# A change to a kernel

A Trainium2 kernel in raw Bass. Each change is traced through the code before it is run; then its result is given, and at the end why.

## The inputs

The reference program's inputs, by name, type and shape:

~~~text
x: float32 [4, 256, 128]
ctx_1024: float32 [4, 256, 128]
g_xattn: float32 [1]
g_ffn: float32 [1]
L0_xattn_wq: float32 [128, 128]
L0_xattn_bq: float32 [128]
L0_xattn_wk: float32 [128, 128]
L0_xattn_bk: float32 [128]
L0_xattn_wv: float32 [128, 128]
L0_xattn_bv: float32 [128]
L0_xattn_wo: float32 [128, 128]
L0_xattn_bo: float32 [128]
L0_xattn_pos_bias: float32 [256, 256]
L0_xattn_gamma: float32 [128]
L0_xattn_beta: float32 [128]
L0_xattn_w1: float32 [128, 512]
L0_xattn_b1: float32 [512]
L0_xattn_w2: float32 [512, 128]
L0_xattn_b2: float32 [128]
L0_ffn_w12: float32 [8, 512, 128]
L0_ffn_w3: float32 [8, 128, 256]
L0_ffn_gate_w: float32 [8, 128]
~~~

## The kernel

This version passes the check below. Parts that the changes do not touch are left out, as marked.

~~~python
from contextlib import ExitStack
import concourse.bass as bass
from concourse import mybir
from concourse.alu_op_type import AluOpType as ALU
F32 = mybir.dt.float32
F32R = mybir.dt.float32r
U32 = mybir.dt.uint32
ACT = mybir.ActivationFunctionType
AX = mybir.AxisListType
P = 128
B, T, D = 4, 256, 128
N = B * T
TILES = N // P
TPB = T // P
HID = 512
HCH = HID // P
E = 8
EH = 256
# ... lines 19 to 21 left out
HALVES = 2
HALF = N // HALVES
HT = TILES // HALVES
UPH = E * ECH
UNITS = HALVES * UPH
STEP_AT = {
    "x stats": (0, 1, 11, 17),
    "emb": (2, 5, 19, 27),
    "emb transposed": (4, 6, 24, 35),
    "keys and values": (7, 8, 30, 40),
    "key maximum": (10, 16, 31, 50),
    "query": (12, 21, 46, 58),
    "emb + bo": (37, 42, 45, 72),
    "x + beta": (38, 44, 57, 85),
    "ekv": (13, 25, 33, 55),
    "ek and ekv transposed": (15, 29, 48, 62),
    "aft": (22, 32, 52, 66),
    "y": (28, 49, 68, 70),
    "attention": (39, 51, 75, 81),
    "z1 stats": (54, 60, 76, 82),
    "n1": (59, 69, 78, 89),
    "a": (65, 77, 86, 92),
    "a + b2": (61, 73, 90, 112),
    "feed forward 0": (71, 83, 95, 99),
    "feed forward 1": (74, 84, 100, 108),
    "feed forward 2": (79, 91, 105, 115),
    "z2 stats": (87, 94, 109, 122),
    "z2 times gamma": (88, 97, 116, 132),
    "x1": (93, 102, 120, 139),
    "xf": (96, 104, 138, 151),
    "xf transposed": (101, 107, 152, 166),
    "xf low": (106, 114, 163, 168),
    "scores": (111, 174),
    "top 2": (118, 188),
# ... lines 56 to 62 stand in the diff
         + [205, 207, 209, 213, 222, 227, 230, 231, 235, 238, 242, 246, 251, 264, 268, 270])
HID_AT = ([123, 125, 135, 136, 142, 145, 150, 158, 162, 176, 178, 182, 187, 189, 200, 201]
          + [208, 211, 218, 219, 225, 229, 233, 237, 240, 244, 248, 254, 262, 265, 273, 274])
SPLIT_AT = ([126, 130, 137, 143, 147, 149, 160, 165, 169, 180, 185, 186, 195, 196, 203, 206]
            + [214, 217, 224, 226, 234, 236, 245, 247, 253, 257, 259, 260, 269, 272, 276, 278])
OUT_AT = ([131, 146, 154, 156, 159, 164, 171, 173, 184, 190, 191, 197, 199, 202, 210, 216]
          + [221, 223, 228, 232, 241, 249, 250, 252, 256, 261, 266, 267, 275, 277, 279, 281])
SUM_AT = [153, 161, 170, 175, 194, 204, 212, 220, 239, 243, 255, 258, 263, 271, 280, 282]
HID_SLOTS = 4
WARM_UPS = 5
def steps():
    timed = [(at, name, i) for name, ats in STEP_AT.items() for i, at in enumerate(ats)]
    timed += [(at, name, None) for name, at in WEIGHTS_AT.items()]
    for name, ats in (("weights high", HI_AT), ("weights low", LO_AT), ("unit in", IN_AT), ("hidden", HID_AT),
                      ("hidden split", SPLIT_AT), ("unit out", OUT_AT), ("expert sum", SUM_AT)):
        timed += [(at, name, i) for i, at in enumerate(ats)]
    return [(name, i) for _, name, i in sorted(timed, key=lambda t: t[0])]
STEPS = steps()
MAIN = [0, 2, 4, 5]
AUX = [1, 3, 4, 5]
# ... lines 83 to 93 stand in the diff
def build(nc, x_in, ctx_in, ident_in, cols_in, rows_in, pos_in, wa_in, w1_in, w2_in, gate_in, experts_in, out):
    with ExitStack() as stack:
        def sb(name, shape, dt=F32):
            return stack.enter_context(nc.sbuf_tensor(name, shape, dt))
        def sem(name):
            return stack.enter_context(nc.semaphore(name))
        x = sb("x", [P, TILES, D])
        cx = sb("cx", [P, TILES, D])
        ident = sb("ident", [P, P])
        cols = sb("cols", [P, N_COLS])
        rows = sb("rows", [P, N_ROWS, D])
        pos = sb("pos", [P, TPB, T])
        gate = sb("gate", [P, E])
        raw = sb("raw", [P, RAW_SLOTS, EXPERT_COLS])
        wa, w1, w2 = sb("wa", [P, 4, D]), sb("w1", [P, HID]), sb("w2", [P, HCH, D])
        ewT = sb("ewT", [P, TPB, T])
        ex_hi, ex_lo = sb("ex_hi", [P, E, EXPERT_COLS], F32R), sb("ex_lo", [P, E, EXPERT_COLS], F32R)
        wmax, wneg = sb("wmax", [P, TPB]), sb("wneg", [P, TPB])
        st = sb("st", [P, 4, TILES, 6])
        mv = sb("mv", [P, 4, TILES, 2])
# ... lines 114 to 135 stand in the diff
        topi = sb("topi", [P, HT, 8], U32)
        topf = sb("topf", [P, HT, 2])
        gap, tgap = sb("gap", [P, HT]), sb("tgap", [P, HT])
        pw = sb("pw", [P, 2, HT])
        chosen = sb("chosen", [P, 2, HT, E])
        probs = sb("probs", [P, HT, E])
        pT = sb("pT", [E, HALF])
        pall = sb("pall", [P, E, HALF])
        p_dram = nc.dram_tensor("p_dram", (HALVES, E, HALF), F32, kind="Internal").ap()
# ... lines 145 to 147 left out
        acc = sb("acc", [P, N])
        bank = [stack.enter_context(nc.psum_tensor(f"bank{i}", [P, 512], F32)) for i in range(8)]
        ld_x = [sem(f"ld_x{b}") for b in range(B)]
        ld_cx = [sem(f"ld_cx{h}") for h in range(HALVES)]
        ld_ident, ld_cols, ld_rows = sem("ld_ident"), sem("ld_cols"), sem("ld_rows")
        ld_pos, ld_gate, ld_wa, ld_w1, ld_w2 = sem("ld_pos"), sem("ld_gate"), sem("ld_wa"), sem("ld_w1"), sem("ld_w2")
        ld_raw = [sem(f"ld_raw{s}") for s in range(RAW_SLOTS)]
        p_out, out_done = sem("p_out"), sem("out_done")
        p_back = [sem(f"p_back{e}") for e in range(E)]
# ... lines 157 to 170 stand in the diff
        xf_done, xfTlo_done = sem("xf_done"), sem("xfTlo_done")
        sc_done, top_done, topi_done, topf_done = sem("sc_done"), sem("top_done"), sem("topi_done"), sem("topf_done")
        gap_done, pw_done, is_done, chosen_done = sem("gap_done"), sem("pw_done"), sem("is_done"), sem("chosen_done")
        probs_done, pT_done = sem("probs_done"), sem("pT_done")
        last_lo_done = sem("last_lo_done")
# ... lines 176 to 188 stand in the diff
        h1_ready, h2_ready, y_ready = sem("h1_ready"), sem("h2_ready"), sem("y_ready")
        def parts(u):
            return (slice(0, T), slice(T, HALF)) if u == UNITS - 1 else (slice(0, HALF),)
        def y_bank(v, part):
            return bank[H1_BANK[(UNITS - ECH) % 2] if part else Y_BANK[v % 2]]
        def tok(b):
            return slice(TPB * b, TPB * b + TPB)
        def f32(ap):
            return ap.bitcast(F32)
        block = stack.enter_context(nc.Block())
        @block.sync
        def _(sp):
            sp.dma_start(x[:, tok(0), :], x_in[:, tok(0), :]).then_inc(ld_x[0], 16)
            sp.dma_start(x[:, tok(1), :], x_in[:, tok(1), :]).then_inc(ld_x[1], 16)
            sp.dma_start(cx[:, 0:HT, :], ctx_in[:, 0:HT, :]).then_inc(ld_cx[0], 16)
            sp.dma_start(wa[:, :, :], wa_in).then_inc(ld_wa, 16)
            for b in (2, 3):
                sp.dma_start(x[:, tok(b), :], x_in[:, tok(b), :]).then_inc(ld_x[b], 16)
            sp.dma_start(cx[:, HT:TILES, :], ctx_in[:, HT:TILES, :]).then_inc(ld_cx[1], 16)
            sp.dma_start(w1[:, :], w1_in).then_inc(ld_w1, 16)
            sp.dma_start(w2[:, :, :], w2_in).then_inc(ld_w2, 16)
            for e in range(E):
# ... lines 211 to 213 left out
            for h in range(HALVES):
# ... lines 215 to 217 left out
                for e in range(E):
# ... lines 219 to 221 left out
            sp.wait_ge(acc_done, E * HALVES)
            sp.dma_start(out[:, HALF:HALF + T], acc[:, HALF:HALF + T]).then_inc(out_done, 16)
            sp.wait_ge(acc_done, E * HALVES + 1)
            sp.dma_start(out[:, HALF + T:N], acc[:, HALF + T:N]).then_inc(out_done, 16)
            sp.wait_ge(out_done, 16 * 3)
        @block.gpsimd
        def _(pool):
            def inv_std(norm, b):
                pool.wait_ge(ve_done[norm], b + 1)
                pool.tensor_tensor(rstd[:, norm, tok(b)], ve[:, norm, tok(b)], mhalf[:, :],
                                   ALU.pow).then_inc(rstd_done[norm], 1)
            def split_low(e, part):
                cut = (slice(0, 2 * EH), slice(2 * EH, EXPERT_COLS))[part]
                pool.wait_ge(whi_done, e + 1)
                pool.tensor_tensor(ex_lo[:, e, cut], raw[:, e % RAW_SLOTS, cut], f32(ex_hi[:, e, cut]),
                                   ALU.subtract).then_inc(wlo_done, 1)
            def x_with_beta(b):
                pool.wait_ge(pre_done, 2)
                pool.wait_ge(xn_done, TPB * (b + 1))
# ... lines 241 to 261 stand in the diff
                if u >= HID_SLOTS:
                    pool.wait_ge(y_ready, u - HID_SLOTS + 1)
                pool.tensor_tensor(hid_lo[:, s, :], hid[:, s, :], f32(hid_hi[:, s, :]),
                                   ALU.subtract).then_inc(hidlo_done, 1)
            pool.memset(mhalf[:, :], -0.5).then_inc(half_set, 1)
            pool.wait_ge(half_set, 1)
# ... lines 268 to 279 stand in the diff
                    inv_std(2, i)
                if step == "x1":
                    inv_std(3, i)
                if step == "weights low":
# ... lines 284 to 286 left out
                if step == "band":
# ... lines 288 to 297 left out
                if step == "exp":
                    pool.wait_ge(ld_rows, 16)
                    pool.wait_ge(gates_done, 2)
                    pool.tensor_scalar(tgamma[:, :], rows[:, R_GAMMA, :], tx[:, 0:1], None,
# ... lines 302 to 309 stand in the diff
            def stats(norm, b, src):
                for i in range(TPB):
                    t = TPB * b + i
                    dve.bn_stats(st[:, norm, t, :], src[:, i, :]).then_inc(st_done[norm], 1)
                for i in range(TPB):
                    t = TPB * b + i
                    dve.wait_ge(st_done[norm], t + 1)
                    dve.bn_aggr(mv[:, norm, t, :], st[:, norm, t, :]).then_inc(mv_done[norm], 1)
                dve.wait_ge(mv_done[norm], TPB * (b + 1))
                dve.tensor_scalar(ve[:, norm, tok(b)], mv[:, norm, tok(b), 1], EPS, None,
                                  ALU.add).then_inc(ve_done[norm], 1)
# ... lines 321 to 324 left out
            def shift_of(norm, b):
                dve.wait_ge(rstd_done[norm], b + 1)
                dve.scalar_tensor_tensor(out=shift[:, norm, tok(b)], in0=mv[:, norm, tok(b), 0], scalar=-1.0,
                                         in1=rstd[:, norm, tok(b)], op0=ALU.mult,
                                         op1=ALU.mult).then_inc(shift_done[norm], 1)
            def ln_x_plus_ctx(b):
                dve.wait_ge(rstd_done[0], b + 1)
                for i in range(TPB):
                    t = TPB * b + i
                    dve.tensor_scalar(emb[:, t, :], x[:, t, :], mean(0, t), inv(0, t),
                                      ALU.subtract, ALU.mult).then_inc(xn_done, 1)
                if b % 2 == 0:
                    dve.wait_ge(ld_cx[b // 2], 16)
                dve.wait_ge(xn_done, TPB * (b + 1))
                dve.tensor_tensor(emb[:, tok(b), :], emb[:, tok(b), :], cx[:, tok(b), :],
# ... lines 340 to 352 stand in the diff
                                         scalar=cols[:, C_BV:C_BV + 1], in1=ekT[:, b, :],
                                         op0=ALU.add, op1=ALU.mult).then_inc(ekv_done, 1)
            def aft_out(b):
                dve.wait_ge(aft_ready, b + 1)
                dve.scalar_tensor_tensor(out=y[:, b, :], in0=eq[:, b, :], scalar=1.0, in1=bank[MAIN[b]][:, T:2 * T],
                                         op0=ALU.add, op1=ALU.mult).then_inc(den_done, 1)
                dve.wait_ge(den_done, b + 1)
                for i in range(TPB):
                    cut = slice(P * i, P * i + P)
                    dve.reciprocal(y[:, b, cut], y[:, b, cut]).then_inc(rden_done, 1)
                    dve.wait_ge(rden_done, TPB * b + i + 1)
                    dve.tensor_tensor(y[:, b, cut], y[:, b, cut], bank[MAIN[b]][:, cut], ALU.mult).then_inc(y_done, 1)
            def tiles_in(psum):
                return psum[:, 0:T].rearrange("p (i d) -> p i d", i=TPB)
            def centred_z2_times_gamma(b):
                dve.wait_ge(mv_done[2], TPB * (b + 1))
                if b == 0:
# ... lines 370 to 376 stand in the diff
                dve.wait_ge(rstd_done[2], b + 1)
                dve.wait_ge(xtb_done, b + 1)
                for i in range(TPB):
                    t = TPB * b + i
                    dve.wait_ge(n2g_done, t + 1)
                    dve.scalar_tensor_tensor(out=x[:, t, :], in0=ab[:, b, i, :], scalar=inv(2, t),
                                             in1=x[:, t, :], op0=ALU.mult, op1=ALU.add).then_inc(x1_done, 1)
                dve.wait_ge(x1_done, TPB * (b + 1))
# ... lines 385 to 392 stand in the diff
                dve.tensor_copy(sc[:, :, :], bank[SCORE_BANK[h]][:, 0:HT * E].rearrange("p (t e) -> p t e", e=E)) \
                   .then_inc(sc_done, 1)
                dve.wait_ge(sc_done, h + 1)
                for t in range(HT):
                    dve.max(top[:, t, :], sc[:, t, :]).then_inc(top_done, 1)
                for t in range(HT):
                    dve.wait_ge(top_done, HT * h + t + 1)
                    dve.max_index(topi[:, t, :], top[:, t, :], sc[:, t, :]).then_inc(topi_done, 1)
                dve.tensor_tensor(gap[:, :], top[:, :, 0], top[:, :, 1], ALU.subtract).then_inc(gap_done, 1)
# ... lines 402 to 404 left out
                for k in range(2):
                    dve.tensor_tensor(chosen[:, k, :, :],
                                      cols[:, C_IOTA:C_IOTA + E].unsqueeze(1).broadcast_to([P, HT, E]),
                                      topf[:, :, k:k + 1].broadcast_to([P, HT, E]),
                                      ALU.is_equal).then_inc(is_done, 1)
            def route(h):
                dve.wait_ge(tgap_done, h + 1)
                for k, slope in ((0, halftf), (1, neghalftf)):
                    dve.tensor_scalar(pw[:, k, :], tgap[:, :], slope[:, 0:1], halftf[:, 0:1],
                                      ALU.mult, ALU.add).then_inc(pw_done, 1)
                for k in range(2):
                    dve.wait_ge(is_done, 2 * h + k + 1)
                    dve.wait_ge(pw_done, 2 * h + k + 1)
                    dve.tensor_tensor(chosen[:, k, :, :], chosen[:, k, :, :],
                                      pw[:, k, :].unsqueeze(2).broadcast_to([P, HT, E]),
                                      ALU.mult).then_inc(chosen_done, 1)
                dve.wait_ge(chosen_done, 2 * (h + 1))
                dve.tensor_tensor(probs[:, :, :], chosen[:, 0, :, :], chosen[:, 1, :, :],
                                  ALU.add).then_inc(probs_done, 1)
            def copy_pT(h):
# ... lines 425 to 427 left out
                dve.tensor_copy(pT[:, :], bank[PT_BANK[h]][0:E, :]).then_inc(pT_done, 1)
            def hidden(u):
                dve.wait_ge(h2_ready, u + 1)
                for i, cut in enumerate(parts(u)):
                    dve.wait_ge(silu_done, u + i + 1)
                    dve.tensor_tensor(hid[:, u % HID_SLOTS, cut], hid[:, u % HID_SLOTS, cut],
                                      bank[H2_BANK[u % 2]][:, cut], ALU.mult).then_inc(hid_done, 1)
            def last_hidden_low():
                s = (UNITS - 1) % HID_SLOTS
                for i, cut in enumerate(parts(UNITS - 1)):
                    dve.wait_ge(hidhi_done, UNITS + i)
                    dve.tensor_tensor(hid_lo[:, s, cut], hid[:, s, cut], f32(hid_hi[:, s, cut]),
                                      ALU.subtract).then_inc(last_lo_done, 1)
            def add_expert(v):
                h, e = divmod(v, E)
                dve.wait_ge(p_back[e], 16 * (h + 1))
                for i, cut in enumerate(parts(ECH * v + ECH - 1)):
                    dve.wait_ge(y_ready, ECH * (v + 1) + i)
                    dve.tensor_tensor(pall[:, e, cut], pall[:, e, cut], y_bank(v, i)[:, cut],
                                      ALU.mult).then_inc(yp_done, 1)
                    if e == 0:
                        dve.wait_ge(x1T_done, 2 * (h + 1))
# ... lines 450 to 452 left out
                    tokens = slice(HALF * h + cut.start, HALF * h + cut.stop)
                    dve.tensor_tensor(acc[:, tokens], acc[:, tokens], pall[:, e, cut], ALU.add).then_inc(acc_done, 1)
            for step, i in STEPS:
                if step == "x stats":
                    dve.wait_ge(ld_x[i], 16)
                    stats(0, i, x[:, tok(i), :])
                if step == "emb":
                    ln_x_plus_ctx(i)
                if step == "key maximum":
                    key_max(i)
                if step == "ekv":
                    key_times_value(i)
                if step == "y":
# ... lines 466 to 485 stand in the diff
                    gated_x1(i)
                if step == "xf":
# ... lines 488 to 493 stand in the diff
                    route(i)
                if step == "probs transposed":
# ... lines 496 to 502 left out
                if step == "exp":
                    for r in range(TPB):
                        dve.wait_ge(band_done, TPB + r + 1)
                        dve.tensor_reduce(wmax[:, r:r + 1], pos[:, r, :], AX.X, ALU.max).then_inc(wmax_done, 1)
                    dve.wait_ge(wmax_done, TPB)
                    dve.tensor_scalar(wneg[:, :], wmax[:, :], -1.0, None, ALU.mult).then_inc(wneg_done, 1)
                    dve.wait_ge(ld_cols, 16)
                    dve.tensor_scalar(negbq[:, :], cols[:, C_BQ:C_BQ + 1], -1.0, None, ALU.mult).then_inc(consts_done, 1)
                    dve.wait_ge(gates_done, 2)
                    dve.tensor_scalar(halftf[:, :], tf[:, :], 0.5, None, ALU.mult).then_inc(consts_done, 1)
                    dve.tensor_scalar(neghalftf[:, :], tf[:, :], -0.5, None, ALU.mult).then_inc(consts_done, 1)
        @block.scalar
        def _(act):
            act.dma_start(ident[:, :], ident_in).then_inc(ld_ident, 16)
            act.dma_start(cols[:, :], cols_in).then_inc(ld_cols, 16)
            act.dma_start(pos[:, :, :], pos_in).then_inc(ld_pos, 16)
            act.dma_start(rows[:, :, :], rows_in).then_inc(ld_rows, 16)
            act.dma_start(gate[:, :], gate_in).then_inc(ld_gate, 16)
            def copy(dst, src):
                return act.activation(dst, src, ACT.Copy)
            def split_high(e):
                act.wait_ge(ld_raw[e % RAW_SLOTS], 16 * (e // RAW_SLOTS + 1))
                copy(ex_hi[:, e, :], raw[:, e % RAW_SLOTS, :]).then_inc(whi_done, 1)
            def normalize(norm, b, dst, src, done):
                act.wait_ge(shift_done[norm], b + 1)
                for i in range(TPB):
                    t = TPB * b + i
                    act.activation(dst(i), src(i), ACT.Identity, bias=shift[:, norm, t:t + 1],
                                   scale=rstd[:, norm, t:t + 1]).then_inc(done, 1)
# ... lines 532 to 537 stand in the diff
                               bias=kbias[:, b:b + 1]).then_inc(ek_done, 1)
            def exp_query(b):
                if b == 0:
                    act.wait_ge(consts_done, 1)
                act.wait_ge(q_ready, b + 1)
                act.activation(eq[:, b, :], bank[MAIN[b]][:, 0:T], ACT.Exp, bias=negbq[:, 0:1],
                               scale=-1.0).then_inc(eq_done, 1)
            def copy_kv(b):
                act.wait_ge(kvT_ready, b + 1)
                copy(kv[:, b, :, :, :].rearrange("p i k d -> p (i k d)"),
                     bank[AUX[b]][:, :]).then_inc(kv_done, 1)
            def a_transposed(b):
                act.wait_ge(n1T_ready, b + 1)
                act.activation(aT[:, b, :], bank[MAIN[b]][:, T:2 * T], ACT.Identity, bias=cols[:, C_BETA:C_BETA + 1],
                               scale=cols[:, C_GAMMA:C_GAMMA + 1]).then_inc(aT_done, 1)
            def relu(b, s):
                act.wait_ge(ff1_ready[b], s + 1)
                for c in range(2):
                    act.activation(hr[:, b, 2 * s + c, :], bank[[AUX, MAIN][s][b]][:, T * c:T * c + T], ACT.Relu,
                                   bias=cols[:, C_B1 + 2 * s + c:C_B1 + 2 * s + c + 1]).then_inc(hr_done[b], 1)
# ... lines 558 to 564 stand in the diff
                if u >= HID_SLOTS:
                    act.wait_ge(hidlo_done, u - HID_SLOTS + 1)
                for cut in parts(u):
                    act.activation(hid[:, u % HID_SLOTS, cut], bank[H1_BANK[u % 2]][:, cut],
                                   ACT.Silu).then_inc(silu_done, 1)
            def hidden_high(u):
                if u >= HID_SLOTS:
                    act.wait_ge(y_ready, u - HID_SLOTS + 1)
                for i, cut in enumerate(parts(u)):
                    act.wait_ge(hid_done, u + i + 1)
# ... lines 575 to 585 stand in the diff
                    exp_query(i)
                if step == "ek and ekv transposed":
                    copy_kv(i)
                if step == "a":
                    a_transposed(i)
                if step == "feed forward 0":
                    relu(i, 0)
                if step == "feed forward 1":
                    relu(i, 1)
                if step == "xf transposed":
                    xfT_high(i)
                if step == "top 2":
                    act.wait_ge(gap_done, i + 1)
                    act.activation(tgap[:, :], gap[:, :], ACT.Tanh, scale=0.5).then_inc(tgap_done, 1)
# ... lines 600 to 605 left out
                if step == "band":
                    act.wait_ge(ld_cols, 16)
                    act.activation(tx[:, :], cols[:, C_GX:C_GX + 1], ACT.Tanh).then_inc(gates_done, 1)
                    act.activation(tf[:, :], cols[:, C_GF:C_GF + 1], ACT.Tanh).then_inc(gates_done, 1)
                if step == "exp":
                    act.wait_ge(wneg_done, 1)
                    for r in range(TPB):
                        act.activation(pos[:, r, :], pos[:, r, :], ACT.Exp, bias=wneg[:, r:r + 1]).then_inc(ew_done, 1)
                if step == "ew":
                    act.wait_ge(ewT_ready, 1)
                    copy(ewT[:, :, :].rearrange("p i t -> p (i t)"), bank[EW_BANK][:, :]).then_inc(ewT_done, 1)
            act.wait_ge(acc_done, E)
            act.dma_start(out[:, 0:HALF], acc[:, 0:HALF]).then_inc(out_done, 16)
        @block.tensor
        def _(pe):
            def product(dst, w_hi, w_lo, m_hi, m_lo, first=True, last=True):
                pe.matmul(dst, w_hi, m_hi, start=first, stop=False)
                pe.matmul(dst, w_hi, m_lo, start=False, stop=False)
                return pe.matmul(dst, w_lo, m_hi, start=False, stop=last)
            def transpose_emb(b):
                pe.wait_ge(emb_done, b + 1)
                for i in range(TPB):
                    mm = pe.transpose(bank[MAIN[b]][:, P * i:P * i + P], emb[:, TPB * b + i, :], ident[:, :])
                mm.then_inc(embT_ready, 1)
            def project(dst, w, b):
                return pe.matmul(dst, wa[:, w, :], embT[:, b, :], start=True, stop=True)
            def keys_values(b):
                if b == 0:
                    pe.wait_ge(ld_wa, 16)
                pe.wait_ge(embT_done, b + 1)
                project(bank[AUX[b]][:, 0:T], WK, b)
                project(bank[AUX[b]][:, T:2 * T], WV, b).then_inc(kv_ready, 1)
            def queries(b):
                if AUX[b] == MAIN[b]:
                    pe.wait_ge(ekv_done, b + 1)
                project(bank[MAIN[b]][:, 0:T], WQ, b).then_inc(q_ready, 1)
            def kvT(b):
                pe.wait_ge(ekv_done, b + 1)
                if AUX[b] == MAIN[b]:
                    pe.wait_ge(eq_done, b + 1)
                for i in range(TPB):
                    for k, src in enumerate((ekvT, ekT)):
                        mm = pe.transpose(bank[AUX[b]][:, P * (2 * i + k):P * (2 * i + k + 1)],
                                          src[:, b, P * i:P * i + P], ident[:, :])
                mm.then_inc(kvT_ready, 1)
            def aft(b):
# ... lines 652 to 655 left out
                for k in (1, 0):
                    for i in range(TPB):
                        mm = pe.matmul(bank[MAIN[b]][:, T * k:T * k + T], kv[:, b, i, k, :], ewT[:, i, :],
# ... lines 659 to 668 stand in the diff
                for i in range(TPB):
                    mm = pe.transpose(bank[MAIN[b]][:, T + P * i:T + P * i + P], n1[:, b, i, :], ident[:, :])
                mm.then_inc(n1T_ready, 1)
            def ff1(b, s):
                if s == 0:
                    if b == 0:
                        pe.wait_ge(ld_w1, 16)
                    pe.wait_ge(aT_done, b + 1)
                elif AUX[b] == MAIN[b]:
                    pe.wait_ge(hr_done[b], HCH // 2)
                for c in range(2):
                    cut = slice(P * (2 * s + c), P * (2 * s + c) + P)
                    mm = pe.matmul(bank[[AUX, MAIN][s][b]][:, T * c:T * c + T], w1[:, cut], aT[:, b, :],
                                   start=True, stop=True)
                mm.then_inc(ff1_ready[b], 1)
            def ff2(b):
# ... lines 685 to 694 stand in the diff
                for i in range(TPB):
                    pe.transpose(bank[AUX[b]][:, T + P * i:T + P * i + P], x[:, TPB * b + i, :], ident[:, :])
                for i in range(TPB):
                    mm = pe.transpose(bank[MAIN[b]][:, P * i:P * i + P], xf[:, b, i, :], ident[:, :])
# ... lines 699 to 712 stand in the diff
                for t in range(HT):
                    mm = pe.transpose(bank[PT_BANK[h]][0:E, P * t:P * t + P], probs[:, t, :], ident[:, :])
                mm.then_inc(pT_ready, 1)
            def expert_in(u):
                h, e, c = u // UPH, u % UPH // ECH, u % ECH
                pe.wait_ge(wlo_done, 2 * e + 1)
                pe.wait_ge(xfTlo_done, 2 * (h + 1))
                pe.wait_ge(x1T_done, 2 * (h + 1))
                tokens = slice(HALF * h, HALF * h + HALF)
                for part, (banks, freed, ready) in enumerate(((H1_BANK, silu_done, h1_ready),
# ... lines 723 to 725 left out
                    cut = slice(EH * part + P * c, EH * part + P * c + P)
                    product(bank[banks[u % 2]][:, :], ex_hi[:, e, cut], ex_lo[:, e, cut],
                            xfT_hi[:, tokens], xfT_lo[:, tokens]).then_inc(ready, 1)
            def expert_out(u):
# ... lines 730 to 735 left out
                cut = slice(2 * EH + D * c, 2 * EH + D * c + D)
                if u < UNITS - 1:
                    pe.wait_ge(hidlo_done, u + 1)
                for i, tokens in enumerate(parts(u + ECH - 1 - c)):
                    if u == UNITS - 1:
                        pe.wait_ge(last_lo_done, i + 1)
                    mm = product(y_bank(v, i)[:, tokens], ex_hi[:, e, cut], ex_lo[:, e, cut],
                                 hid_hi[:, u % HID_SLOTS, tokens], hid_lo[:, u % HID_SLOTS, tokens],
                                 first=(c == 0), last=(c == ECH - 1))
                    if u == UNITS - 1 or i + 1 == len(parts(u + ECH - 1 - c)):
                        mm.then_inc(y_ready, 1)
# ... lines 747 to 750 left out
            for step, i in STEPS:
# ... lines 752 to 771 left out
                if step == "xf transposed":
                    xf_x1_T(i)
                if step == "scores":
                    scores(i)
                if step == "probs transposed":
# ... lines 777 to 781 left out
                if step == "exp":
                    pe.wait_ge(ew_done, TPB)
                    for k in range(TPB):
                        for r in range(TPB):
                            mm = pe.transpose(bank[EW_BANK][:, T * k + P * r:T * k + P * r + P],
                                              pos[:, r, P * k:P * k + P], ident[:, :])
                    mm.then_inc(ewT_ready, 1)
def kernel(**inputs):
    import numpy as np
# ... lines 791 to 793 left out
    g = {k: np.asarray(v) for k, v in inputs.items()}
    a = {k[len("L0_xattn_"):]: v for k, v in g.items() if k.startswith("L0_xattn_")}
    f = {k[len("L0_ffn_"):]: v for k, v in g.items() if k.startswith("L0_ffn_")}
    def token_rows(v):
        return v.reshape(TILES, P, D).transpose(1, 0, 2)
# ... lines 799 to 807 stand in the diff
        "x_in": token_rows(g["x"]),
        "ctx_in": token_rows(g["ctx_1024"]),
        "ident_in": np.eye(P, dtype=np.float32),
        "cols_in": cols,
        "rows_in": rows,
        "pos_in": a["pos_bias"].reshape(TPB, P, T).transpose(1, 0, 2),
        "wa_in": np.stack([a[n] for n in ("wq", "wk", "wv", "wo")], axis=1),
        "w1_in": a["w1"],
        "w2_in": a["w2"].reshape(HCH, P, D).transpose(1, 0, 2),
# ... lines 817 to 820 left out
    feeds = {k: np.ascontiguousarray(v) for k, v in feeds.items()}
    aps = [nc.dram_tensor(k, v.shape, mb.dt.from_np(v.dtype), kind="ExternalInput").ap() for k, v in feeds.items()]
    out = nc.dram_tensor("out", (P, N), mb.dt.float32, kind="ExternalOutput").ap()
    build(nc, *aps, out)
    done = run_bass_kernel_spmd(nc, [feeds], core_ids=[0])
    return done.results[0]["out"].T.reshape(B, T, D)
~~~

## The check

Each version is built for the chip and then run in the instruction-level simulator with its race detector on. The run must end, and the outputs must be finite and agree with the reference within bounds. A version can fail by a data race, a semaphore race, a deadlock, NaN or inf, wrong values, a read of memory that it has not written, or a refusal by the build. The simulator fills memory that was never written with NaN and refuses most reads of bytes that still belong to an earlier tile.

## Change 1, to the kernel above

~~~diff
--- before.py
+++ after.py
@@ -56,7 +56,7 @@
     "route": (134, 193),
     "probs transposed": (140, 215),
 }
-WEIGHTS_AT = {"band": 3, "exp": 9, "ew": 14}
+WEIGHTS_AT = {"band": 3, "exp": 9, "ew": 14, "gate low": 22.5}
 HI_AT = [18, 23, 26, 41, 64, 67, 113, 124]
 LO_AT = [20, 34, 36, 43, 47, 53, 56, 63, 80, 98, 103, 110, 117, 129, 133, 172]
 IN_AT = ([119, 121, 127, 128, 141, 144, 148, 155, 157, 167, 177, 179, 181, 183, 192, 198]
@@ -83,11 +83,11 @@
 H1_BANK, H2_BANK, Y_BANK = [0, 1], [2, 3], [6, 7]
 EW_BANK = 7
 SCORE_BANK, PT_BANK = [7, 4], [7, 5]
-C_BQ, C_BK, C_BV, C_GAMMA, C_BETA, C_B1 = 0, 1, 2, 3, 4, 5
+C_BQ, C_BK, C_BV, C_GAMMA, C_BETA, C_BO, C_B2, C_B1 = 0, 1, 2, 3, 4, 5, 6, 7
 C_GX = C_B1 + HCH
 C_GF, C_IOTA = C_GX + 1, C_GX + 2
 N_COLS = C_IOTA + E
-R_GAMMA, R_BETA, R_BO, R_B2, N_ROWS = 0, 1, 2, 3, 4
+R_GAMMA, R_BETA, N_ROWS = 0, 1, 2
 WQ, WK, WV, WO = 0, 1, 2, 3
 RAW_SLOTS = 4
 EXPERT_COLS = 2 * EH + ECH * D
@@ -114,22 +114,22 @@
         ve = sb("ve", [P, 4, TILES])
         rstd, shift = sb("rstd", [P, 4, TILES]), sb("shift", [P, 4, TILES])
         mhalf = sb("mhalf", [P, TPB])
-        kmax, kneg, kbias = sb("kmax", [P, B]), sb("kneg", [P, B]), sb("kbias", [P, B])
+        kneg, kbias = sb("kneg", [P, B]), sb("kbias", [P, B])
         negbq = sb("negbq", [P, 1])
         tx, tf = sb("tx", [P, 1]), sb("tf", [P, 1])
         halftf, neghalftf = sb("halftf", [P, 1]), sb("neghalftf", [P, 1])
         tgamma, tbeta = sb("tgamma", [P, D]), sb("tbeta", [P, D])
         emb = sb("emb", [P, TILES, D])
-        embT = sb("embT", [P, B, T])
+        embT, embT_bo = sb("embT", [P, B, T]), sb("embT_bo", [P, B, T])
         ekT, ekvT, eq = sb("ekT", [P, B, T]), sb("ekvT", [P, B, T]), sb("eq", [P, B, T])
         kv = sb("kv", [P, B, TPB, 2, D])
         y = sb("y", [P, B, T])
         n1 = sb("n1", [P, B, TPB, D])
-        aT = sb("aT", [P, B, T])
+        aT, aT_b2 = sb("aT", [P, B, T]), sb("aT_b2", [P, B, T])
         ab = sb("ab", [P, B, TPB, D])
         hr = sb("hr", [P, B, HCH, T])
         xf = sb("xf", [P, B, TPB, D])
-        xfT = sb("xfT", [P, N])
+        gate_hi, gate_lo = sb("gate_hi", [P, E], F32R), sb("gate_lo", [P, E], F32R)
         xfT_hi, xfT_lo = sb("xfT_hi", [P, N], F32R), sb("xfT_lo", [P, N], F32R)
         sc = sb("sc", [P, HT, E])
         top = sb("top", [P, HT, 8])
@@ -157,14 +157,14 @@
         half_set, band_done, pre_done, wlo_done = sem("half_set"), sem("band_done"), sem("pre_done"), sem("wlo_done")
         rstd_done = [sem(f"rstd{k}_done") for k in range(4)]
         shift_done = [sem(f"shift{k}_done") for k in range(4)]
-        hidlo_done, xtb_done, embb_done = sem("hidlo_done"), sem("xtb_done"), sem("embb_done")
+        hidlo_done, xtb_done = sem("hidlo_done"), sem("xtb_done")
         consts_done, zeros_done = sem("consts_done"), sem("zeros_done")
         wmax_done, wneg_done = sem("wmax_done"), sem("wneg_done")
         st_done = [sem(f"st{k}_done") for k in range(4)]
         mv_done = [sem(f"mv{k}_done") for k in range(4)]
         ve_done = [sem(f"ve{k}_done") for k in range(4)]
         xn_done, emb_done = sem("xn_done"), sem("emb_done")
-        kmax_done, kneg_done, kbias_done, ekv_done = sem("kmax_done"), sem("kneg_done"), sem("kbias_done"), sem("ekv_done")
+        kneg_done, kbias_done, ekv_done = sem("kneg_done"), sem("kbias_done"), sem("ekv_done")
         den_done, rden_done, y_done = sem("den_done"), sem("rden_done"), sem("y_done")
         n1_done = sem("n1_done")
         n2g_done, x1_done = sem("n2g_done"), sem("x1_done")
@@ -176,13 +176,13 @@
         hid_done, yp_done, acc_done = sem("hid_done"), sem("yp_done"), sem("acc_done")
         gates_done, ew_done, ewT_done, whi_done = sem("gates_done"), sem("ew_done"), sem("ewT_done"), sem("whi_done")
         embT_done, ek_done, eq_done, kv_done = sem("embT_done"), sem("ek_done"), sem("eq_done"), sem("kv_done")
-        aT_done = sem("aT_done")
+        aT_done, embTbo_done, aTb2_done = sem("aT_done"), sem("embTbo_done"), sem("aTb2_done")
         hr_done, ff1_ready = [sem(f"hr{b}_done") for b in range(B)], [sem(f"ff1_{b}_ready") for b in range(B)]
-        xfT_done, xfThi_done, x1T_done, tgap_done = sem("xfT_done"), sem("xfThi_done"), sem("x1T_done"), sem("tgap_done")
+        xfThi_done, x1T_done, tgap_done = sem("xfThi_done"), sem("x1T_done"), sem("tgap_done")
+        gatehi_done, gatelo_done = sem("gatehi_done"), sem("gatelo_done")
         silu_done, hidhi_done = sem("silu_done"), sem("hidhi_done")
         ewT_ready, embT_ready, kv_ready, q_ready = sem("ewT_ready"), sem("embT_ready"), sem("kv_ready"), sem("q_ready")
         kvT_ready, aft_ready, attn_ready = sem("kvT_ready"), sem("aft_ready"), sem("attn_ready")
-        z1_done, z2_done, ag_done, ab_done = sem("z1_done"), sem("z2_done"), sem("ag_done"), sem("ab_done")
         n1T_ready, ff2_ready = sem("n1T_ready"), sem("ff2_ready")
         xfT_ready = sem("xfT_ready")
         sc_ready, pT_ready = sem("sc_ready"), sem("pT_ready")
@@ -241,21 +241,6 @@
                 pool.tensor_tensor(x[:, tok(b), :], x[:, tok(b), :],
                                    tbeta[:, :].unsqueeze(1).broadcast_to([P, TPB, D]),
                                    ALU.add).then_inc(xtb_done, 1)
-            def emb_plus_bo(b):
-                pool.wait_ge(embT_ready, b + 1)
-                pool.tensor_tensor(emb[:, tok(b), :], emb[:, tok(b), :],
-                                   rows[:, R_BO, :].unsqueeze(1).broadcast_to([P, TPB, D]),
-                                   ALU.add).then_inc(embb_done, 1)
-            def a_plus_b2(b):
-                pool.wait_ge(n1_done, TPB * (b + 1))
-                pool.tensor_tensor(ab[:, b, :, :], n1[:, b, :, :],
-                                   rows[:, R_GAMMA, :].unsqueeze(1).broadcast_to([P, TPB, D]),
-                                   ALU.mult).then_inc(ag_done, 1)
-                pool.wait_ge(ag_done, b + 1)
-                pool.wait_ge(pre_done, 3)
-                pool.tensor_tensor(ab[:, b, :, :], ab[:, b, :, :],
-                                   rows[:, R_B2, :].unsqueeze(1).broadcast_to([P, TPB, D]),
-                                   ALU.add).then_inc(ab_done, 1)
             def hidden_low(u):
                 pool.wait_ge(hidhi_done, u + 1)
                 s = u % HID_SLOTS
@@ -268,12 +253,8 @@
             for step, i in STEPS:
                 if step == "x stats":
                     inv_std(0, i)
-                if step == "emb + bo":
-                    emb_plus_bo(i)
                 if step == "x + beta":
                     x_with_beta(i)
-                if step == "a + b2":
-                    a_plus_b2(i)
                 if step == "z1 stats":
                     inv_std(1, i)
                 if step == "z2 stats":
@@ -302,8 +283,6 @@
                                        ALU.mult).then_inc(pre_done, 1)
                     pool.tensor_scalar(tbeta[:, :], rows[:, R_BETA, :], tx[:, 0:1], None,
                                        ALU.mult).then_inc(pre_done, 1)
-                    pool.tensor_tensor(rows[:, R_B2, :], rows[:, R_B2, :], rows[:, R_BETA, :],
-                                       ALU.add).then_inc(pre_done, 1)
         @block.vector
         def _(dve):
             dve.memset(zeros[:, :], 0.0).then_inc(zeros_done, 1)
@@ -340,13 +319,12 @@
                                   ALU.add).then_inc(emb_done, 1)
             def key_max(b):
                 dve.wait_ge(kv_ready, b + 1)
-                dve.tensor_reduce(kmax[:, b:b + 1], bank[AUX[b]][:, 0:T], AX.X, ALU.max).then_inc(kmax_done, 1)
-                dve.wait_ge(kmax_done, b + 1)
-                dve.tensor_scalar(kneg[:, b:b + 1], kmax[:, b:b + 1], cols[:, C_BK:C_BK + 1], -1.0,
-                                  ALU.add, ALU.mult).then_inc(kneg_done, 1)
+                dve.tensor_reduce(kneg[:, b:b + 1], bank[AUX[b]][:, 0:T], AX.X, ALU.max,
+                                  negate=True).then_inc(kneg_done, 1)
                 dve.wait_ge(kneg_done, b + 1)
-                dve.tensor_scalar(kbias[:, b:b + 1], kneg[:, b:b + 1], cols[:, C_BK:C_BK + 1], None,
-                                  ALU.add).then_inc(kbias_done, 1)
+                dve.scalar_tensor_tensor(out=kbias[:, b:b + 1], in0=kneg[:, b:b + 1], scalar=cols[:, C_BK:C_BK + 1],
+                                         in1=cols[:, C_BK:C_BK + 1], op0=ALU.subtract,
+                                         op1=ALU.add).then_inc(kbias_done, 1)
             def key_times_value(b):
                 dve.wait_ge(ek_done, b + 1)
                 dve.scalar_tensor_tensor(out=ekvT[:, b, :], in0=bank[AUX[b]][:, T:2 * T],
@@ -370,7 +348,7 @@
                     dve.wait_ge(pre_done, 2)
                 for i in range(TPB):
                     t = TPB * b + i
-                    dve.scalar_tensor_tensor(out=ab[:, b, i, :], in0=ab[:, b, i, :],
+                    dve.scalar_tensor_tensor(out=ab[:, b, i, :], in0=tiles_in(bank[AUX[b]])[:, i, :],
                                              scalar=mean(2, t),
                                              in1=tgamma[:, :], op0=ALU.subtract, op1=ALU.mult).then_inc(n2g_done, 1)
             def gated_x1(b):
@@ -385,8 +363,7 @@
                 stats(3, b, x[:, tok(b), :])
             def xfT_low(b):
                 dve.wait_ge(xfThi_done, b + 1)
-                dve.wait_ge(xfT_done, b + 1)
-                dve.tensor_tensor(xfT_lo[:, T * b:T * b + T], xfT[:, T * b:T * b + T],
+                dve.tensor_tensor(xfT_lo[:, T * b:T * b + T], bank[MAIN[b]][:, 0:T],
                                   f32(xfT_hi[:, T * b:T * b + T]), ALU.subtract).then_inc(xfTlo_done, 1)
             def pick_top2(h):
                 dve.wait_ge(sc_ready, h + 1)
@@ -466,20 +443,12 @@
                     aft_out(i)
                 if step == "z1 stats":
                     dve.wait_ge(attn_ready, i + 1)
-                    dve.wait_ge(embb_done, i + 1)
-                    dve.tensor_tensor(n1[:, i, :, :], tiles_in(bank[AUX[i]]), emb[:, tok(i), :],
-                                      ALU.add).then_inc(z1_done, 1)
-                    dve.wait_ge(z1_done, i + 1)
-                    stats(1, i, n1[:, i, :, :])
+                    stats(1, i, tiles_in(bank[AUX[i]]))
                 if step == "n1":
                     shift_of(1, i)
                 if step == "z2 stats":
                     dve.wait_ge(ff2_ready, i + 1)
-                    dve.wait_ge(ab_done, i + 1)
-                    dve.tensor_tensor(ab[:, i, :, :], tiles_in(bank[AUX[i]]), ab[:, i, :, :],
-                                      ALU.add).then_inc(z2_done, 1)
-                    dve.wait_ge(z2_done, i + 1)
-                    stats(2, i, ab[:, i, :, :])
+                    stats(2, i, tiles_in(bank[AUX[i]]))
                 if step == "z2 times gamma":
                     centred_z2_times_gamma(i)
                 if step == "x1":
@@ -488,6 +457,9 @@
                     shift_of(3, i)
                 if step == "xf low":
                     xfT_low(i)
+                if step == "gate low":
+                    dve.wait_ge(gatehi_done, 1)
+                    dve.tensor_tensor(gate_lo[:, :], gate[:, :], f32(gate_hi[:, :]), ALU.subtract).then_inc(gatelo_done, 1)
                 if step == "top 2":
                     pick_top2(i)
                 if step == "route":
@@ -532,6 +504,16 @@
             def copy_embT(b):
                 act.wait_ge(embT_ready, b + 1)
                 copy(embT[:, b, :], bank[MAIN[b]][:, 0:T]).then_inc(embT_done, 1)
+            def embT_plus_bo(b):
+                if b == 0:
+                    act.wait_ge(ld_cols, 16)
+                act.wait_ge(embT_done, b + 1)
+                act.activation(embT_bo[:, b, :], embT[:, b, :], ACT.Identity,
+                               bias=cols[:, C_BO:C_BO + 1]).then_inc(embTbo_done, 1)
+            def aT_plus_b2(b):
+                act.wait_ge(aT_done, b + 1)
+                act.activation(aT_b2[:, b, :], aT[:, b, :], ACT.Identity,
+                               bias=cols[:, C_B2:C_B2 + 1]).then_inc(aTb2_done, 1)
             def exp_key(b):
                 act.wait_ge(kbias_done, b + 1)
                 act.activation(ekT[:, b, :], bank[AUX[b]][:, 0:T], ACT.Exp,
@@ -558,7 +540,6 @@
             def xfT_high(b):
                 act.wait_ge(xfT_ready, b + 1)
                 copy(xfT_hi[:, T * b:T * b + T], bank[MAIN[b]][:, 0:T]).then_inc(xfThi_done, 1)
-                copy(xfT[:, T * b:T * b + T], bank[MAIN[b]][:, 0:T]).then_inc(xfT_done, 1)
                 copy(acc[:, T * b:T * b + T], bank[AUX[b]][:, T:2 * T]).then_inc(x1T_done, 1)
             def silu(u):
                 act.wait_ge(h1_ready, u + 1)
@@ -575,11 +556,18 @@
                     copy(hid_hi[:, u % HID_SLOTS, cut], hid[:, u % HID_SLOTS, cut]).then_inc(hidhi_done, 1)
             for step, i in STEPS:
                 if step == "n1":
-                    normalize(1, i, lambda k: n1[:, i, k, :], lambda k: n1[:, i, k, :], n1_done)
+                    normalize(1, i, lambda k: n1[:, i, k, :], lambda k: bank[AUX[i]][:, P * k:P * k + P], n1_done)
                 if step == "xf":
                     normalize(3, i, lambda k: xf[:, i, k, :], lambda k: x[:, TPB * i + k, :], xf_done)
                 if step == "keys and values":
                     copy_embT(i)
+                if step == "emb + bo":
+                    embT_plus_bo(i)
+                if step == "a + b2":
+                    aT_plus_b2(i)
+                if step == "gate low":
+                    act.wait_ge(ld_gate, 16)
+                    copy(gate_hi[:, :], gate[:, :]).then_inc(gatehi_done, 1)
                 if step == "key maximum":
                     exp_key(i)
                 if step == "query":
@@ -659,10 +647,14 @@
                                        start=(i == 0), stop=(i == TPB - 1))
                 mm.then_inc(aft_ready, 1)
             def attention(b):
-                for i in range(TPB):
-                    pe.wait_ge(y_done, TPB * b + (TPB if AUX[b] == MAIN[b] else i + 1))
-                    mm = pe.matmul(bank[AUX[b]][:, P * i:P * i + P], y[:, b, P * i:P * i + P], wa[:, WO, :],
-                                   start=True, stop=True)
+                pe.wait_ge(embTbo_done, b + 1)
+                if AUX[b] == MAIN[b]:
+                    pe.wait_ge(y_done, TPB * (b + 1))
+                for i in range(TPB):
+                    cut = slice(P * i, P * i + P)
+                    pe.matmul(bank[AUX[b]][:, cut], embT_bo[:, b, cut], ident[:, :], start=True, stop=False)
+                    pe.wait_ge(y_done, TPB * b + i + 1)
+                    mm = pe.matmul(bank[AUX[b]][:, cut], y[:, b, cut], wa[:, WO, :], start=False, stop=True)
                 mm.then_inc(attn_ready, 1)
             def n1T(b):
                 pe.wait_ge(n1_done, TPB * (b + 1))
@@ -685,10 +677,13 @@
                 if b == 0:
                     pe.wait_ge(ld_w2, 16)
                 pe.wait_ge(hr_done[b], HCH)
-                for i in range(TPB):
+                pe.wait_ge(aTb2_done, b + 1)
+                for i in range(TPB):
+                    cut = slice(P * i, P * i + P)
+                    pe.matmul(bank[AUX[b]][:, cut], aT_b2[:, b, cut], ident[:, :], start=True, stop=False)
                     for c in range(HCH):
-                        mm = pe.matmul(bank[AUX[b]][:, P * i:P * i + P], hr[:, b, c, P * i:P * i + P], w2[:, c, :],
-                                       start=(c == 0), stop=(c == HCH - 1))
+                        mm = pe.matmul(bank[AUX[b]][:, cut], hr[:, b, c, cut], w2[:, c, :],
+                                       start=False, stop=(c == HCH - 1))
                 mm.then_inc(ff2_ready, 1)
             def xf_x1_T(b):
                 pe.wait_ge(xf_done, TPB * (b + 1))
@@ -699,14 +694,14 @@
                 mm.then_inc(xfT_ready, 1)
             def scores(h):
                 if h == 0:
-                    pe.wait_ge(ld_gate, 16)
-                pe.wait_ge(xfT_done, 2 * (h + 1))
+                    pe.wait_ge(gatelo_done, 1)
+                pe.wait_ge(xfTlo_done, 2 * (h + 1))
                 if SCORE_BANK[h] in MAIN:
                     pe.wait_ge(x1T_done, 2 * (h + 1))
                 for t in range(HT):
                     cut = slice(HALF * h + P * t, HALF * h + P * t + P)
-                    mm = pe.matmul(bank[SCORE_BANK[h]][:, E * t:E * t + E], xfT[:, cut], gate[:, :],
-                                   start=True, stop=True)
+                    mm = product(bank[SCORE_BANK[h]][:, E * t:E * t + E], xfT_hi[:, cut], xfT_lo[:, cut],
+                                 gate_hi[:, :], gate_lo[:, :])
                 mm.then_inc(sc_ready, 1)
             def probsT(h):
                 pe.wait_ge(probs_done, h + 1)
@@ -799,9 +794,9 @@
     def on_partitions(v):
         return v.reshape(-1, P).T
     iota = np.tile(np.arange(E, dtype=np.float32), (P, 1))
-    cols = np.concatenate([on_partitions(a[n]) for n in ("bq", "bk", "bv", "gamma", "beta", "b1")]
+    cols = np.concatenate([on_partitions(a[n]) for n in ("bq", "bk", "bv", "gamma", "beta", "bo", "b2", "b1")]
                           + [np.tile(g[n].reshape(1, 1), (P, 1)) for n in ("g_xattn", "g_ffn")] + [iota], axis=1)
-    rows = np.stack([np.tile(a[n], (P, 1)) for n in ("gamma", "beta", "bo", "b2")], axis=1)
+    rows = np.stack([np.tile(a[n], (P, 1)) for n in ("gamma", "beta")], axis=1)
     experts = np.concatenate([f["w12"].transpose(2, 0, 1),
                               f["w3"].reshape(E, D, ECH, P).transpose(3, 0, 2, 1).reshape(P, E, ECH * D)], axis=2)
     feeds = {
~~~

### Trace

1. The hunks in the diff's order.
 - WEIGHTS_AT gains "gate low" at 22.5.
 - Constants: C_BO and C_B2 are columns 5 and 6, C_B1 becomes 7, N_ROWS becomes 2.
 - Buffers: kmax and xfT go; embT_bo, aT_b2, gate_hi and gate_lo come.
 - Semaphores: embb_done, kmax_done, xfT_done, z1_done, z2_done, ag_done and ab_done go; embTbo_done, aTb2_done, gatehi_done and gatelo_done come.
 - GpSimd: emb_plus_bo, a_plus_b2 and the third pre_done increment go.
 - key_max: kneg by a negated reduce, kbias by one scalar_tensor_tensor.
 - centred_z2_times_gamma, z1 stats, z2 stats and n1 read bank[AUX[b]]; xfT_low reads bank[MAIN[b]].
 - ScalarE gains embT_plus_bo, aT_plus_b2 and the gate_hi copy; VectorE gains gate_lo.
 - PE: attention and ff2 start with an identity matmul; scores uses the three-matmul product.
 - Host: cols gains bo and b2; rows keeps gamma and beta.

2. Columns. The host order is "bq","bk","bv","gamma","beta","bo","b2","b1". The first seven have 128 values each, so one column apiece, indices 0 to 6, and b1 has HCH = 4 columns from 7. C_GX = 11, C_GF = 12, C_IOTA = 13. The concatenation puts g_xattn at 11, g_ffn at 12 and iota from 13, so they agree. Rows 0 and 1 are gamma and beta, as R_GAMMA and R_BETA say.

3. pre_done now reaches 2. Printed waits are `pool.wait_ge(pre_done, 2)` and `dve.wait_ge(pre_done, 2)`; the wait for 3 left with a_plus_b2. Closed for the printed lines.

4. key_max. The old value was -(max + bk) + bk; the new one is (-max - bk) + bk, if `negate=True` negates the result. `kneg_done` is waited on before kneg is read. The column load is waited on by VectorE in "exp" at step 9, ahead of step 10. exp_key waits `kbias_done`, so the ScalarE read of the bank follows the reduce.

5. Does embT_plus_bo meet its input? It runs on ScalarE at steps 37, 42, 45, 72 and waits `act.wait_ge(embT_done, b + 1)`. copy_embT runs on the same engine under "keys and values" at 7, 8, 30, 40. Each pair is in order: 7 < 37, 8 < 42, 30 < 45, 40 < 72. PE needs embTbo_done at 39, 51, 75, 81, which are all later. This closes by the table.

6. The attention banks. For b = 0 the identity matmul writes bank 1 ahead of the wait for y. Bank 1 was last read by copy_kv; aft's wait is left out, but attention follows aft on PE and aft reads kv. For b = 2, AUX = MAIN = 4, and `pe.wait_ge(y_done, TPB * (b + 1))` comes before the first write, so aft's result has been consumed. The groups in one bank are opened one after another: start=True, accumulate, then the next i. The Trainium skill's PSUM page says start clears bits, not data, so the finished first half stays.

7. Does aT_plus_b2 meet its input in the same way? The lines are `act.wait_ge(aT_done, b + 1)` and then an activation from aT[:, b, :]. It is called on ScalarE under `if step == "a + b2":`. STEP_AT gives "a + b2": (61, 73, 90, 112). The diff does not change that row; it was chosen for the GpSimd version, which waited on n1_done and not on aT_done.

8. Who increments aT_done? Only a_transposed: `scale=cols[:, C_GAMMA:C_GAMMA + 1]).then_inc(aT_done, 1)`, called on ScalarE under `if step == "a":`. That row is "a": (65, 77, 86, 92). STEPS is sorted by position, and GpSimd, VectorE, ScalarE and PE walk the same list.
 - b = 0: ScalarE reaches step 61 with aT_done = 0 and waits for 1. The increment stands at step 65 in its own stream, behind the wait.
 - b = 1: step 73 would need 2, while the second increment stands at 77. The same defect.
 - b = 2: 86 precedes 90, in order. b = 3: 92 precedes 112, in order.

9. Can anything release the wait at step 61? aT_done is a single semaphore, no other printed line increments it, and ScalarE's calls are in one Python loop with a_transposed after aT_plus_b2. The skill's page on the advanced details describes a sequencer that reads instructions in turn, and its PSUM page calls the ScalarE queue strict FIFO. So the later activation cannot pass the earlier one that waits. The wait is never met, whatever the timing of the other engines.

10. What stops with it? ff1(0, 0) on PE at step 71 waits `pe.wait_ge(aT_done, b + 1)`. ff2, z2 stats, x1 and the experts then stall, and `act.wait_ge(acc_done, E)` is never reached. The SP queue's output waits on acc_done stay unmet too.

11. The scores order. scores(0) at 111 on PE now waits xfTlo_done 2, while xf low for b = 1 is at 114 on VectorE. VectorE's work up to 114 needs ff2 for b = 2 (PE 105) and xf transposed for b = 1 (PE 107), both ahead of 111. This is no cycle by itself.

12. xfT_low for b = 2 and 3. VectorE reads bank 4 or 5 after xfThi_done, while ScalarE's next copy reads `bank[AUX[b]][:, T:2 * T]`, the same bank. For b = 3 nothing orders the two. The Trainium skill's PSUM page counts two engines reading one bank and quadrant at once as a collision. It lies at steps 166 to 168, far past step 61, so this run never gets there.

13. The remaining PSUM reads. n1 reads AUX after shift_done[1], hence after the stats; ff1 rewrites AUX only after aT_done, which follows n1_done. The z2 reads end before n2g_done, and xf_x1_T follows through xf_done. gate_hi and gate_lo are written at 22.5 behind ld_gate and gatehi_done, and scores waits gatelo_done. All of these close.

14. Weighing. The self-wait of ScalarE at step 61 is certain on every schedule and comes before the possible bank conflict of step 12. No printed operand points to a refusal, though the spelling of `negate=True` is not shown elsewhere. Up to step 61 the new accesses traced are ordered. The forecast is a deadlock: ScalarE waits for aT_done = 1, which only its own later instruction would produce.

Verdict before the run: it deadlocks (chance of passing: 2 in 100).

### Result

The version was refused by the build.

~~~text
AssertionError: ran out of SBUF while allocating tensor acc (dt.float32[128, 1024]); need 4096B, have 1632B (base=227712, top=229344)
  line 819, in kernel: build(nc, *aps, out)
  line 148, in build: acc = sb("acc", [P, N])
  line 97, in sb: return stack.enter_context(nc.sbuf_tensor(name, shape, dt))
~~~

## Trying a fix

The message says that `acc` needs 4096 bytes a partition and 1632 remain, 2464 short. The change drops `xfT` (4096), two rows (1024) and `kmax`, but adds `embT_bo` and `aT_b2`, 4096 each, and small gate tiles. A repair has to free 2464 bytes. `emb` holds 4096 and is dead per batch once `embT_ready` counts its transposes; `embT_plus_bo` starts behind `embT_done`, so its result can go there without another wait. Reusing `embT` would need, for batch 2, a wait for the query projection at 46 or a step behind it. The trace had missed space, but its steps 7 to 9 found a deadlock behind it: "a + b2" must follow "a" at 65 and 77, and ff2 at 79 and 91 waits for it. Its step 12 found `xfT_low` sharing a bank with the `acc` copy; waiting for `x1T_done` orders them.

~~~diff
--- before.py
+++ after.py
@@ -42,5 +42,5 @@
     "n1": (59, 69, 78, 89),
     "a": (65, 77, 86, 92),
-    "a + b2": (61, 73, 90, 112),
+    "a + b2": (65.5, 77.5, 90, 112),
     "feed forward 0": (71, 83, 95, 99),
     "feed forward 1": (74, 84, 100, 108),
@@ -121,5 +121,5 @@
         tgamma, tbeta = sb("tgamma", [P, D]), sb("tbeta", [P, D])
         emb = sb("emb", [P, TILES, D])
-        embT, embT_bo = sb("embT", [P, B, T]), sb("embT_bo", [P, B, T])
+        embT = sb("embT", [P, B, T])
         ekT, ekvT, eq = sb("ekT", [P, B, T]), sb("ekvT", [P, B, T]), sb("eq", [P, B, T])
         kv = sb("kv", [P, B, TPB, 2, D])
@@ -364,4 +364,5 @@
             def xfT_low(b):
                 dve.wait_ge(xfThi_done, b + 1)
+                dve.wait_ge(x1T_done, b + 1)
                 dve.tensor_tensor(xfT_lo[:, T * b:T * b + T], bank[MAIN[b]][:, 0:T],
                                   f32(xfT_hi[:, T * b:T * b + T]), ALU.subtract).then_inc(xfTlo_done, 1)
@@ -509,5 +510,5 @@
                     act.wait_ge(ld_cols, 16)
                 act.wait_ge(embT_done, b + 1)
-                act.activation(embT_bo[:, b, :], embT[:, b, :], ACT.Identity,
+                act.activation(emb[:, tok(b), :].rearrange("p i d -> p (i d)"), embT[:, b, :], ACT.Identity,
                                bias=cols[:, C_BO:C_BO + 1]).then_inc(embTbo_done, 1)
             def aT_plus_b2(b):
@@ -653,5 +654,5 @@
                 for i in range(TPB):
                     cut = slice(P * i, P * i + P)
-                    pe.matmul(bank[AUX[b]][:, cut], embT_bo[:, b, cut], ident[:, :], start=True, stop=False)
+                    pe.matmul(bank[AUX[b]][:, cut], emb[:, TPB * b + i, :], ident[:, :], start=True, stop=False)
                     pe.wait_ge(y_done, TPB * b + i + 1)
                     mm = pe.matmul(bank[AUX[b]][:, cut], y[:, b, cut], wa[:, WO, :], start=False, stop=True)
~~~

Without `embT_bo`, 5728 bytes stand before `acc` and 1632 after it. Each slice of `emb` is overwritten only after its transposes and read only behind `embTbo_done`. ScalarE now meets "a + b2" after "a" for every batch, and before PE needs it; the wait for `x1T_done` names a copy that no VectorE step holds back. What remains open is `negate=True`, the small products with `gate_hi` and `gate_lo`, and left-out readers of `emb`. These weigh less than the closed faults. Chance of passing: 84 in 100.

The patched version passed the check.

The run confirms that `acc` fits and that the patched version ends with right values; it was not run on a chip. The patch cures the refusal and the traced deadlock. The `x1T_done` wait, not tested alone, gives up the overlap of two reads; for batches 0 and 1, in different banks, it over-orders. "no VectorE step holds back" is false: the copy follows `shift_of(3, b)`. `y` could have held `aT_b2`.

## Why change 1 failed

Every `sb(...)` tensor is entered on one `ExitStack` and keeps its bytes until the stack closes, so sizes add up whether or not their uses overlap in time. The allocator in the build applies this rule. Unpadded, the change grows the total by 8264 − 5136 = 3128 B. The earlier version had about 664 B to spare, and that margin is what protected it.

On a chip. The build refuses this version, so no program exists and nothing reaches a chip.

The trace in hindsight. No step added up SBUF. Step 1 listed `embT_bo` and `aT_b2` as buffers that "come", and step 14 concluded that "No printed operand points to a refusal" without sizing them.

The sizes were within reach. `IN_AT` has 32 entries, so ECH is 2 and EXPERT_COLS is 768. Taking `hid`, `hid_hi` and `hid_lo` at [P, 4, 512] from their indexing, these and the buffers whose shapes are printed come to 213984 B with `acc`. The Trainium skill's SBUF page puts about 208 KiB (212992 B) in reach after the 16 KiB descriptor scratch.

The self-wait of steps 7 to 9 stands in the code, but it was not run, because the build stopped first. The patched version removes it with "a + b2" at 65.5, 77.5, 90, 112.

The bank conflict of step 12 was not run either. In the patched version `xfT_low` waits for `x1T_done`, so its read of the bank follows ScalarE's copy into `acc`.

To carry over. When a change adds or enlarges SBUF tensors, add and subtract their bytes per partition and compare the total with the usable space before tracing waits, since a build refusal comes ahead of any deadlock in the run.
